# A change to a kernel

A Trainium2 kernel in Tile. Each change is traced through the code before it is run; then its result is given, and at the end why.

## The reference

~~~python
import numpy as np
import jax
import jax.numpy as jnp
def _softmax(x, axis=-1):
    return jax.nn.softmax(x, axis=axis)
def _gelu(x):
    return jax.nn.gelu(x, approximate=True)
def _silu(x):
    return jax.nn.silu(x)
def _sigmoid(x):
    return jax.nn.sigmoid(x)
def _layernorm(x, axis=-1, eps=1e-05):
    m = jnp.mean(x, axis=axis, keepdims=True)
    v = jnp.var(x, axis=axis, keepdims=True)
    return (x - m) / jnp.sqrt(v + eps)
def _scatter_add(tgt, idx, src, axis=0):
    return tgt.at[idx].add(src)
def _segment_sum(src, seg, n):
    return jax.ops.segment_sum(src, seg, n)
kernel_name = 'mk_gnn_preln_d1_gnn_r8_733625'
def setup_inputs(seed: int=0):
    np.random.seed(seed)
    _w = jnp.asarray
    def _rec_inputs():
        import jax
        import jax.numpy as jnp
        _gk = jax.random.key(seed)
        x = -0.0005963 + 1.001 * jax.random.normal(jax.random.fold_in(_gk, 1), (384, 1024), jnp.float32)
        _s = jax.random.randint(jax.random.fold_in(_gk, 2), (3072,), 0, 384, jnp.int32)
        _d = jax.random.randint(jax.random.fold_in(_gk, 3), (3072,), 0, 384, jnp.int32)
        _loop = jnp.arange(384, dtype=jnp.int32)
        src = jnp.concatenate([_s, _d, _loop])
        dst = jnp.concatenate([_d, _s, _loop])
        _o = jnp.argsort(dst, stable=True)
        src = src[_o]
        dst = dst[_o]
        edge_type_5 = jax.random.randint(jax.random.fold_in(_gk, 12), (6528,), 0, 5, jnp.int32)
        return (x, src, dst, edge_type_5)
    x, src, dst, edge_type_5 = _rec_inputs()
    def _L0_gnn_setup():
        import jax, jax.numpy as jnp
        import numpy as np
        N = 384
        E = 12288
        IN_F = 1024
        OUT_F = 1024
        H = 16
        D = OUT_F // H
        NUM_ETYPES = 4
        def _build_mask(edge_index, edge_type, edge_type_weights, dtype):
            src, dst = (edge_index[0], edge_index[1])
            w = jax.nn.softplus(edge_type_weights)
            mask = jnp.full((N, N), -jnp.inf, dtype=dtype)
            mask = mask.at[src, dst].set(w[edge_type - 1])
            diag = jnp.diagonal(mask)
            idx = jnp.arange(N)
            mask = mask.at[idx, idx].set(jnp.where(jnp.isneginf(diag), w[3], diag))
            return mask
        key = jax.random.key(seed)
        ks = jax.random.split(key, 20)
        p = lambda k, shape: jax.random.normal(k, shape, dtype=jnp.float32) * 0.02
        return {'x': jax.random.normal(ks[0], (N, IN_F), dtype=jnp.float32), 'edge_index': jax.random.randint(ks[1], (2, E), 0, N), 'edge_type': jax.random.randint(ks[2], (E,), 1, NUM_ETYPES + 1), 'edge_type_weights': jnp.ones((NUM_ETYPES,), jnp.float32) + 0.1 * jax.random.normal(ks[3], (NUM_ETYPES,), dtype=jnp.float32), 'wq': p(ks[4], (OUT_F, IN_F)), 'bq': p(ks[5], (OUT_F,)), 'wk': p(ks[6], (OUT_F, IN_F)), 'bk': p(ks[7], (OUT_F,)), 'wv': p(ks[8], (OUT_F, IN_F)), 'bv': p(ks[9], (OUT_F,)), 'wiq': p(ks[10], (OUT_F, OUT_F)), 'biq': p(ks[11], (OUT_F,)), 'wik': p(ks[12], (OUT_F, OUT_F)), 'bik': p(ks[13], (OUT_F,)), 'wiv': p(ks[14], (OUT_F, OUT_F)), 'biv': p(ks[15], (OUT_F,)), 'wo': p(ks[16], (OUT_F, OUT_F)), 'bo': p(ks[17], (OUT_F,))}
    _L0_gnn_all = _L0_gnn_setup()
    _L0_gnn_in = {k: v for k, v in _L0_gnn_all.items() if k in ('edge_type_weights', 'wq', 'bq', 'wk', 'bk', 'wv', 'bv', 'wiq', 'biq', 'wik', 'bik', 'wiv', 'biv', 'wo', 'bo')}
    del _L0_gnn_all
    return {'x': x, 'src': src, 'dst': dst, 'edge_type_5': edge_type_5, 'L0_gnn_edge_type_weights': _L0_gnn_in['edge_type_weights'], 'L0_gnn_wq': _L0_gnn_in['wq'], 'L0_gnn_bq': _L0_gnn_in['bq'], 'L0_gnn_wk': _L0_gnn_in['wk'], 'L0_gnn_bk': _L0_gnn_in['bk'], 'L0_gnn_wv': _L0_gnn_in['wv'], 'L0_gnn_bv': _L0_gnn_in['bv'], 'L0_gnn_wiq': _L0_gnn_in['wiq'], 'L0_gnn_biq': _L0_gnn_in['biq'], 'L0_gnn_wik': _L0_gnn_in['wik'], 'L0_gnn_bik': _L0_gnn_in['bik'], 'L0_gnn_wiv': _L0_gnn_in['wiv'], 'L0_gnn_biv': _L0_gnn_in['biv'], 'L0_gnn_wo': _L0_gnn_in['wo'], 'L0_gnn_bo': _L0_gnn_in['bo']}
def reference(x, src, dst, edge_type_5, L0_gnn_edge_type_weights, L0_gnn_wq, L0_gnn_bq, L0_gnn_wk, L0_gnn_bk, L0_gnn_wv, L0_gnn_bv, L0_gnn_wiq, L0_gnn_biq, L0_gnn_wik, L0_gnn_bik, L0_gnn_wiv, L0_gnn_biv, L0_gnn_wo, L0_gnn_bo):
    import jax
    import jax.numpy as jnp
    def _L0_gnn_ref(x, edge_index, edge_type, edge_type_weights, wq, bq, wk, bk, wv, bv, wiq, biq, wik, bik, wiv, biv, wo, bo):
        import jax, jax.numpy as jnp
        import numpy as np
        N = 384
        E = 12288
        IN_F = 1024
        OUT_F = 1024
        H = 16
        D = OUT_F // H
        NUM_ETYPES = 4
        def _build_mask(edge_index, edge_type, edge_type_weights, dtype):
            src, dst = (edge_index[0], edge_index[1])
            w = jax.nn.softplus(edge_type_weights)
            mask = jnp.full((N, N), -jnp.inf, dtype=dtype)
            mask = mask.at[src, dst].set(w[edge_type - 1])
            diag = jnp.diagonal(mask)
            idx = jnp.arange(N)
            mask = mask.at[idx, idx].set(jnp.where(jnp.isneginf(diag), w[3], diag))
            return mask
        q = x @ wq.T + bq
        k = x @ wk.T + bk
        v = x @ wv.T + bv
        q2 = (q @ wiq.T + biq).reshape(N, H, D).transpose(1, 0, 2)
        k2 = (k @ wik.T + bik).reshape(N, H, D).transpose(1, 0, 2)
        v2 = (v @ wiv.T + biv).reshape(N, H, D).transpose(1, 0, 2)
        mask = _build_mask(edge_index, edge_type, edge_type_weights, x.dtype)
        scale = 1.0 / np.sqrt(D).astype(np.float32)
        scores = jnp.einsum('hnd,hmd->hnm', q2, k2) * scale + mask[None]
        attn = jax.nn.softmax(scores, axis=-1)
        out = jnp.einsum('hnm,hmd->hnd', attn, v2)
        out = out.transpose(1, 0, 2).reshape(N, OUT_F)
        return out @ wo.T + bo
    edge_index = jnp.stack([src, dst])
    h = jnp.maximum(_layernorm(x, axis=-1), 0.0)
    x = x + _L0_gnn_ref(h, edge_index, edge_type_5, L0_gnn_edge_type_weights, L0_gnn_wq, L0_gnn_bq, L0_gnn_wk, L0_gnn_bk, L0_gnn_wv, L0_gnn_bv, L0_gnn_wiq, L0_gnn_biq, L0_gnn_wik, L0_gnn_bik, L0_gnn_wiv, L0_gnn_biv, L0_gnn_wo, L0_gnn_bo)
    return x
_drawn_inputs = setup_inputs
def setup_inputs(seed=0):
    import zlib
    import numpy as np
    out = dict(_drawn_inputs(seed))
    spreads = {}
    factors = {'L0_gnn_edge_type_weights': 61.398,
     'L0_gnn_wq': 8.0,
     'L0_gnn_bq': 8.0,
     'L0_gnn_wk': 8.0,
     'L0_gnn_bk': 64.0,
     'L0_gnn_bv': 7.187,
     'L0_gnn_wiq': 8.0,
     'L0_gnn_biq': 35.58,
     'L0_gnn_wik': 8.0,
     'L0_gnn_bik': 64.0,
     'L0_gnn_biv': 4.526,
     'L0_gnn_bo': 2.887}
    for name, (base, spread) in spreads.items():
        noise = np.random.default_rng([zlib.crc32(name.encode()), seed]).standard_normal(out[name].shape)
        drawn = base * np.exp(spread * noise) if base else spread * noise
        out[name] = jnp.asarray(drawn.astype(out[name].dtype))
    for name, factor in factors.items():
        out[name] = (out[name] * factor).astype(out[name].dtype)
    return out
~~~

## The kernel

This version passes the check below.

~~~python
from contextlib import ExitStack
import concourse.bass as bass
import concourse.tile as tile
from concourse import mybir
from concourse.masks import make_identity
from concourse._compat import with_exitstack
F32 = mybir.dt.float32
F32R = mybir.dt.float32r
I32 = mybir.dt.int32
AF = mybir.ActivationFunctionType
OP = mybir.AluOpType
N, D, NT, KT, NP = 384, 1024, 3, 8, 8
E = 6528
EC = E // 128
CELLS = N * N
EPS = 1e-5
@with_exitstack
def gnn_kernel(ctx: ExitStack, tc: tile.TileContext, x, edges, erows, etw, wq, wk, wv, wiq, wik, wiv, wo,
               bcol, biv, bo, out):
    nc = tc.nc
    const = ctx.enter_context(tc.tile_pool(name="const", bufs=1))
    big = ctx.enter_context(tc.tile_pool(name="big", bufs=1))
    wpool = ctx.enter_context(tc.tile_pool(name="wpool", bufs=4))
    work = ctx.enter_context(tc.tile_pool(name="work", bufs=2))
    psum = ctx.enter_context(tc.tile_pool(name="psum", bufs=2, space=bass.MemoryType.PSUM))
    dram = ctx.enter_context(tc.tile_pool(name="dram", bufs=1, space=bass.MemoryType.DRAM))
    ctx.enter_context(tc.manual_schedule())
    def bank(tag):
        return psum.tile([128, 512], F32, tag=tag, name=tag)
    def gtile(tag):
        return big.tile([128, 2, KT, N], F32R, tag=tag, name=tag)
    chunks = [("v", m) for m in range(8)] + [("q", m) for m in range(8)]
    chunks += [("iv", k) for k in range(8)] + [("k", m) for m in range(8)]
    for p in range(8):
        chunks += [("iq", p), ("ik", p)]
    chunks += [("o", k) for k in range(8)]
    W = {"v": wv, "q": wq, "k": wk, "iq": wiq, "ik": wik, "iv": wiv, "o": wo}
    raw, whl = {}, {}
    NCH = len(chunks)
    SPLIT_ENG = {}
    def load(w):
        if w >= NCH:
            return
        n, m = chunks[w]
        raw[w] = wpool.tile([128, D], F32, tag="raw", name="raw", bufs=3)
        nc.sync.dma_start(raw[w], W[n][m])
    def split(w, lo_eng=None, dst=None):
        if w >= NCH:
            return
        if dst is None:
            t = wpool.tile([128, 2, D], F32R, tag="whl", name="whl", bufs=4)
            hi, lo = t[:, 0, :], t[:, 1, :]
        else:
            hi, lo = dst
        whl[w] = (hi, lo)
        nc.scalar.activation(hi, raw[w], AF.Copy)
        (lo_eng or nc.vector).tensor_tensor(lo, raw[w], hi.bitcast(F32), OP.subtract)
    G3 = gtile("g3")
    xall = G3.bitcast(F32).rearrange("p a k n -> p (a k n)")
    xt = [xall[:, t * D:(t + 1) * D] for t in range(NT)]
    xn = [xall[:, (NT + t) * D:(NT + t + 1) * D] for t in range(NT)]
    for t in range(NT):
        nc.sync.dma_start(xt[t], x[t * 128:(t + 1) * 128, :])
    load(0)
    ert = work.tile([128, N], F32, tag="e", name="er", bufs=6)
    er = ert[:EC, :256].bitcast(I32).rearrange("p (a j) -> p a j", a=2)
    nc.sync.dma_start(er, erows)
    ed = const.tile([128, 3 * EC], I32, name="ed")
    nc.sync.dma_start(ed, edges)
    load(1)
    bc = const.tile([128, 40], F32, name="bc")
    nc.sync.dma_start(bc, bcol)
    ew = const.tile([128, 4], F32, name="ew")
    nc.sync.dma_start(ew, etw.partition_broadcast(128))
    load(2)
    ident = const.tile([128, 128], F32, name="ident")
    make_identity(nc, ident)
    upper = const.tile([128, 128], F32, name="upper")
    nc.gpsimd.memset(upper, 1.0)
    nc.gpsimd.affine_select(upper, upper, pattern=[[1, 128]], compare_op=OP.is_gt, fill=0.0, base=0,
                            channel_multiplier=-1)
    epsc = const.tile([128, 1], F32, name="epsc")
    nc.vector.memset(epsc, EPS)
    sq = const.tile([128, 1], F32, name="sq")
    nc.scalar.activation(sq, epsc, AF.Sqrt)
    hT = gtile("g1")
    lnv = [work.tile([128, 8], F32, tag="mv", name="mv", bufs=3) for _ in range(NT)]
    def ln_stats(t):
        st = work.tile([128, 2, 6], F32, tag="bn", name="bn")
        for h in range(2):
            nc.vector.bn_stats(st[:, h, :], xt[t][:, h * 512:(h + 1) * 512])
        nc.vector.bn_aggr(lnv[t][:, 0:2], st)
    def ln_sqrt(t):
        nc.scalar.activation(lnv[t][:, 3:4], lnv[t][:, 1:2], AF.Sqrt, bias=epsc)
    def ln_scale(t):
        mv = lnv[t]
        ve, sd, y, a, b, nb = (mv[:, i:i + 1] for i in range(2, 8))
        nc.vector.tensor_scalar(ve, mv[:, 1:2], EPS, None, op0=OP.add)
        nc.vector.reciprocal(y, sd)
        nc.vector.scalar_tensor_tensor(a, y, y, ve, op0=OP.mult, op1=OP.mult)
        nc.vector.tensor_scalar(a, a, -0.5, 1.5, op0=OP.mult, op1=OP.add)
        nc.vector.tensor_tensor(b, y, a, OP.mult)
        nc.vector.scalar_tensor_tensor(nb, mv[:, 0:1], -1.0, b, op0=OP.mult, op1=OP.mult)
    def ln_norm(t):
        nc.scalar.activation(xn[t], xt[t], AF.Identity, bias=lnv[t][:, 7:8], scale=lnv[t][:, 6:7])
    def ln_transpose(t):
        pss = []
        for half in range(2):
            ps = bank("st"[half])
            for j in range(4):
                k = half * 4 + j
                nc.tensor.transpose(ps[:, j * 128:(j + 1) * 128], xn[t][:, k * 128:(k + 1) * 128], ident)
            pss.append(ps)
        return pss
    def ln_hi(t, half, ps):
        hi = hT[:, 0, half * 4:half * 4 + 4, t * 128:(t + 1) * 128]
        nc.scalar.activation(hi, ps.rearrange("p (k n) -> p k n", k=4), AF.Relu)
    def ln_lo(t, half, ps):
        hi = hT[:, 0, half * 4:half * 4 + 4, t * 128:(t + 1) * 128]
        lo = hT[:, 1, half * 4:half * 4 + 4, t * 128:(t + 1) * 128]
        nc.vector.scalar_tensor_tensor(lo, ps.rearrange("p (k n) -> p k n", k=4), 0.0, hi.bitcast(F32),
                                       op0=OP.max, op1=OP.subtract)
    for i in range(36):
        ps = bank("g")
        nc.tensor.transpose(ps[:, :128], ident, ident)
    ln_stats(0)
    ln_sqrt(0)
    ln_scale(0)
    ln_stats(1)
    ln_norm(0)
    ln_sqrt(1)
    ln_scale(1)
    ln_stats(2)
    ln_sqrt(2)
    ln_norm(1)
    ln_scale(2)
    p0 = ln_transpose(0)
    ln_hi(0, 0, p0[0])
    ln_norm(2)
    ln_hi(0, 1, p0[1])
    ln_lo(0, 0, p0[0])
    ln_lo(0, 1, p0[1])
    split(0, nc.gpsimd)
    p1 = ln_transpose(1)
    ln_hi(1, 0, p1[0])
    ln_hi(1, 1, p1[1])
    ln_lo(1, 0, p1[0])
    ln_lo(1, 1, p1[1])
    p2 = ln_transpose(2)
    ln_hi(2, 0, p2[0])
    ln_hi(2, 1, p2[1])
    ln_lo(2, 0, p2[0])
    ln_lo(2, 1, p2[1])
    split(1, nc.gpsimd)
    key = const.tile([128, EC], F32, name="key")
    cnt = const.tile([128, EC], F32, name="cnt")
    val = const.tile([128, EC], F32, name="val")
    idx = const.tile([128, EC], I32, name="idx")
    w8 = const.tile([128, 12], F32, name="w8")
    tmpe = ed.bitcast(F32).rearrange("p (a c) -> p a c", a=3)
    dump = const.tile([128, 1], F32, name="dump")
    tabs = [dram.tile([CELLS + 128, 1], F32, name=f"tab{g}") for g in range(2)]
    ma = const.tile([128, NT, N], F32, name="ma")
    krow = dram.tile([EC, 128], F32, name="krow")
    PC = 17
    mbt = {}
    SPLITC = 26
    def mask_init():
        nc.vector.tensor_scalar(w8[:, 0:4], ew, 0.0, None, op0=OP.max)
        nc.vector.scalar_tensor_tensor(w8[:, 4:8], ew, -1.0, ew, op0=OP.mult, op1=OP.min)
        nc.scalar.activation(w8[:, 4:8], w8[:, 4:8], AF.Exp)
        nc.scalar.activation(w8[:, 4:8], w8[:, 4:8], AF.Ln, bias=1.0)
        nc.vector.tensor_tensor(w8[:, 4:8], w8[:, 4:8], w8[:, 0:4], OP.add)
        nc.vector.tensor_scalar(w8[:, 4:8], w8[:, 4:8], 8.0, None, op0=OP.mult)
        src, dst, ty = (tmpe[:, i, :] for i in range(3))
        nc.vector.tensor_copy(ed.bitcast(F32), ed)
        nc.vector.scalar_tensor_tensor(key, src, float(N), dst, op0=OP.mult, op1=OP.add)
        nc.vector.tensor_scalar(val, ty, 0.0, w8[:, 7:8], op0=OP.is_equal, op1=OP.mult)
        for i in range(4):
            nc.vector.tensor_scalar(src, ty, float(i + 1), w8[:, 4 + i:5 + i], op0=OP.is_equal, op1=OP.mult)
            nc.vector.tensor_tensor(val, val, src, OP.add)
        nc.gpsimd.iota(dump.bitcast(I32), pattern=[[0, 1]], base=CELLS, channel_multiplier=1)
        nc.vector.tensor_copy(w8[:, 8:9], dump.bitcast(I32))
    def key_rows():
        kr = work.tile([128, N], F32, tag="e", name="kr", bufs=6)
        kf = ert[:EC, :256].rearrange("p (a j) -> p a j", a=2)
        nc.vector.tensor_copy(kf, er)
        nc.vector.scalar_tensor_tensor(kr[:EC, :128], kf[:, 0, :], float(N), kf[:, 1, :], op0=OP.mult, op1=OP.add)
        nc.sync.dma_start(krow, kr[:EC, :128])
    rows = {}
    def key_load(g):
        t = work.tile([128, 2, NT, N], F32R, tag="pt", name="rows")
        rows[g] = t.bitcast(F32).rearrange("p a k n -> p (a k n)")[:, :PC * 128]
        nc.sync.dma_start(rows[g], krow[g * PC:(g + 1) * PC, :].rearrange("c j -> (c j)").partition_broadcast(128))
    def mask_tables():
        mbs = work.tile([128, 2, NT, N], F32R, tag="pt", name="mbs")
        mb = mbt["m"] = mbs[:, 0, :, :].bitcast(F32)
        mbt["s"] = mbs[:, 1, :, :].bitcast(I32)
        nc.vector.memset(mb, -1.0)
        nc.vector.memset(ma, -3.0e38)
        for j in range(NT):
            blk = ma[:, j, j * 128:(j + 1) * 128]
            nc.vector.tensor_scalar(blk, ident, 3.0e38, -3.0e38, op0=OP.mult, op1=OP.add)
            nc.vector.scalar_tensor_tensor(blk, ident, w8[:, 7:8], blk, op0=OP.mult, op1=OP.add)
        for g, m in enumerate((ma, mb)):
            nc.sync.dma_start(tabs[g][:CELLS, :].rearrange("(j p m) o -> p j (m o)", p=128, m=N), m)
            nc.sync.dma_start(tabs[g][CELLS:, :], m[:, 0, 0:1])
    sc_order = []
    for i in range(SPLITC):
        sc_order.append(i)
        if SPLITC + i < EC:
            sc_order.append(SPLITC + i)
    def mask_detect(c):
        g, j = divmod(c, PC)
        junk = work.tile([128, 128], mybir.dt.bfloat16, tag="junk", name="junk", bufs=1)
        nc.vector.scalar_tensor_tensor(junk, rows[g][:, j * 128:(j + 1) * 128], key[:, c:c + 1], upper,
                                       op0=OP.is_equal, op1=OP.mult, accum_out=cnt[:, c:c + 1])
    def mask_index(cs):
        t0 = tmpe[:, 0, cs]
        nc.vector.tensor_scalar(t0, key[:, cs], -1.0, w8[:, 8:9], op0=OP.mult, op1=OP.add)
        nc.vector.scalar_tensor_tensor(t0, cnt[:, cs], 0.5, t0, op0=OP.is_gt, op1=OP.mult)
        nc.vector.tensor_tensor(t0, t0, key[:, cs], OP.add)
        nc.vector.tensor_copy(idx[:, cs], t0)
    def mask_scatter(i):
        c = sc_order[i]
        nc.gpsimd.indirect_dma_start(out=tabs[0 if c < SPLITC else 1],
                                     out_offset=bass.IndirectOffsetOnAxis(ap=idx[:, c:c + 1], axis=0),
                                     in_=val[:, c:c + 1], in_offset=None)
    def mask_finish():
        for g, m in enumerate((ma, mbt["m"])):
            nc.sync.dma_start(m, tabs[g][:CELLS, :].rearrange("(j p m) o -> p j (m o)", p=128, m=N))
    def mask_select():
        nc.vector.tensor_scalar(mbt["s"], mbt["m"], 0.0, None, op0=OP.is_ge)
        nc.vector.copy_predicated(ma, mbt["s"], mbt["m"])
    def mm3(ps, lhi, llo, rhi, rlo, first, last):
        nc.tensor.matmul(ps, lhi, rhi, start=first, stop=False)
        nc.tensor.matmul(ps, lhi, rlo, start=False, stop=False)
        nc.tensor.matmul(ps, llo, rhi, start=False, stop=last)
    def colmm(ps, w, src, k):
        hi, lo = whl[w]
        mm3(ps[:, :N], hi[:, k * 128:(k + 1) * 128], lo[:, k * 128:(k + 1) * 128],
            src[:, 0, k, :], src[:, 1, k, :], k == 0, k == KT - 1)
    def evac(ps, hi, lo, bias):
        nc.scalar.activation(hi, ps[:, :N], AF.Identity, bias=bias)
        nc.vector.scalar_tensor_tensor(lo, ps[:, :N], bias, hi.bitcast(F32), op0=OP.add, op1=OP.subtract)
    w = 0
    pend = []
    def flush():
        while pend:
            pend.pop(0)()
    def slot_head(w):
        load(w + 3)
        flush()
        split(w + 2)
    def proj(src, dst, bidx, extra=None):
        nonlocal w
        for m in range(8):
            slot_head(w)
            ps = bank("g")
            for k in range(KT):
                colmm(ps, w, src, k)
            pend.append(lambda ps=ps, m=m: evac(ps, dst[:, 0, m, :], dst[:, 1, m, :],
                                                bc[:, bidx * 8 + m:bidx * 8 + m + 1]))
            if extra:
                extra(m)
            w += 1
    def extra_v(m):
        if m == 0:
            key_rows()
            key_load(0)
            key_load(1)
            mask_init()
        elif m <= 5:
            if m == 3:
                key_load(2)
            for c in range(11 * (m - 1), min(EC, 11 * m)):
                mask_detect(c)
            if m == 5:
                mask_index(slice(0, EC))
        elif m == 6:
            mask_tables()
        else:
            biv_load()
            scatters(4)
    nsc = [0]
    def scatters(n):
        for _ in range(n):
            if nsc[0] < EC:
                mask_scatter(nsc[0])
                nsc[0] += 1
    bivs = {}
    def biv_load():
        t = work.tile([128, 2, 2, N], F32R, tag="ks", name="bivt")
        bivs["b"] = t.bitcast(F32).rearrange("p a k n -> p (a k n)")[:, 0:D]
        nc.sync.dma_start(bivs["b"], biv.partition_broadcast(128))
    vT = gtile("g2")
    proj(hT, vT, 2, extra_v)
    qT = gtile("g3")
    proj(hT, qT, 0, lambda m: scatters(3))
    vhl = big.tile([128, NT, NP, 4, 64], F32R, tag="g4", name="vhl")
    accs = [bank("stasta"[i]) for i in range(6)]
    for k in range(8):
        slot_head(w)
        hi, lo = whl[w]
        for t in range(NT):
            for h in range(2):
                mm3(accs[t * 2 + h], vT[:, 0, k, t * 128:(t + 1) * 128], vT[:, 1, k, t * 128:(t + 1) * 128],
                    hi[:, h * 512:(h + 1) * 512], lo[:, h * 512:(h + 1) * 512], k == 0, k == KT - 1)
        scatters(3)
        w += 1
    def v2_evac(i):
        t, h = divmod(i, 2)
        tv = work.tile([128, 4, 2, 64], F32, tag="tv", name="tv")
        nc.vector.tensor_tensor(tv.rearrange("p a b c -> p (a b c)"), accs[i], bivs["b"][:, h * 512:(h + 1) * 512], OP.add)
        hi = vhl[:, t, h * 4:h * 4 + 4, 0:4:3, :]
        nc.scalar.activation(hi, tv, AF.Copy)
        nc.vector.tensor_tensor(vhl[:, t, h * 4:h * 4 + 4, 1:3, :], tv, hi.bitcast(F32), OP.subtract)
    def extra_k(m):
        if 0 < m <= 6:
            pend.append(lambda: v2_evac(m - 1))
        scatters(1)
        if m == 5:
            mask_finish()
        if m == 7:
            pend.append(mask_select)
    kT = gtile("g2")
    proj(hT, kT, 1, extra_k)
    flush()
    ao = gtile("g1")
    stacks = {}
    gps = {}
    def qk_done(w):
        n, p = chunks[w]
        nat = work.tile([128, 2, N], F32R, tag="nat", name="nat", bufs=2)
        evac(gps[w], nat[:, 0, :], nat[:, 1, :], bc[:, (3 if n == "iq" else 4) * 8 + p:(3 if n == "iq" else 4) * 8 + p + 1])
        nf = nat.bitcast(F32)
        if n == "iq":
            qs = work.tile([128, 2, N], F32R, tag="qs", name="qs")
            qf = qs.bitcast(F32)
            nc.sync.dma_start(qf[0:64, 0, :], nf[0:64, 0, :])
            nc.sync.dma_start(qf[64:128, 0, :], nf[0:64, 1, :])
            nc.sync.dma_start(qf[0:64, 1, :], nf[64:128, 1, :])
            nc.sync.dma_start(qf[64:128, 1, :], nf[64:128, 0, :])
            stacks["q", p] = qs
        else:
            ks = work.tile([128, 2, 2, N], F32R, tag="ks", name="ks")
            kf = ks.bitcast(F32)
            for o in range(2):
                for r in range(2):
                    nc.sync.dma_start(kf[r * 64:(r + 1) * 64, o, :, :], nf[o * 64:(o + 1) * 64, :, :])
            stacks["k", p] = ks
    def fill_qk():
        nonlocal w
        lo_sel = 0
        for p in range(8):
            for n in ("iq", "ik"):
                load(w + 3)
                if pendq:
                    pendq.pop(0)()
                split_late(w + 2)
                gps[w] = bank("g")
                src = qT if n == "iq" else kT
                for k in range(KT):
                    colmm(gps[w], w, src, k)
                    yield 3
                pendq.append(lambda w=w: qk_done(w))
                w += 1
        pendq.pop(0)()
    pendq = []
    W0 = 32
    WO = NCH - 8
    def split_late(w2):
        if w2 >= NCH:
            return
        split(w2, nc.gpsimd if w2 % 2 else None)
    otile = {}
    oacc = {}
    def wo_prep(k):
        if k < 2:
            return
        if k == 4:
            otile[0] = gtile("g3").rearrange("p a k n -> p (a k n)")
        if k == 7:
            otile[1] = gtile("g2").rearrange("p a k n -> p (a k n)")
        dst = None
        if k >= 4:
            g, b = otile[0 if k < 7 else 1], (k - 4) * 2048 if k < 7 else 0
            dst = (g[:, b:b + 1024], g[:, b + 1024:b + 2048])
        split(WO + k, None, dst)
    def omm(t, h, k):
        hi, lo = whl[WO + k]
        mm3(oacc[t, h], ao[:, 0, k, t * 128:(t + 1) * 128], ao[:, 1, k, t * 128:(t + 1) * 128],
            hi[:, h * 512:(h + 1) * 512], lo[:, h * 512:(h + 1) * 512], k == 0, k == KT - 1)
    def fill_o():
        for h in range(2):
            oacc[0, h] = bank("g")
        for k in range(7):
            if k < 6:
                wo_prep(k + 2)
            if k + 3 < 8 and k >= 0:
                load_o(k + 3)
            for h in range(2):
                omm(0, h, k)
                yield 4
    def load_o(k):
        if WO + k not in raw:
            load(WO + k)
    st_ps, es, sts, tps, pts, avs, aof = {}, {}, {}, {}, {}, {}, {}
    S = 48
    def do_S(i):
        h, t = divmod(i, 3)
        p, o = divmod(h, 2)
        qs, ks = stacks["q", p], stacks["k", p]
        ps = st_ps[i] = bank("s")
        for s in range(2):
            nc.tensor.matmul(ps[:, :N], qs[:, o, t * 128:(t + 1) * 128], ks[:, o, s, :], start=(s == 0), stop=(s == 1))
    def do_ttr(i):
        t = i % 3
        e = es[i] = work.tile([128, N], F32, tag="e", name="e", bufs=6)
        s = sts[i] = work.tile([128, 4], F32, tag="s", name="s", bufs=8)
        nc.vector.tensor_tensor_reduce(e, st_ps.pop(i)[:, :N], ma[:, t, :], -0.125, 3.0e38, OP.add, OP.min, s[:, 0:1])
    def do_exp(i):
        s = sts[i]
        nc.scalar.activation(es[i], es[i], AF.Exp, bias=s[:, 0:1], scale=-1.0, accum_out=s[:, 1:2])
    def do_norm(i):
        s = sts[i]
        nc.vector.reciprocal(s[:, 2:3], s[:, 1:2])
        nc.gpsimd.tensor_tensor(es[i], es[i], s[:, 2:3].to_broadcast([128, N]), OP.mult)
    def do_T(i):
        ps = tps[i] = bank("t")
        for k in range(3):
            nc.tensor.transpose(ps[:, k * 128:(k + 1) * 128], es[i][:, k * 128:(k + 1) * 128], ident)
    def do_pt(i):
        h, t = divmod(i, 3)
        if t == 0:
            pts[h] = work.tile([128, 2, 3, N], F32R, tag="pt", name="pt")
        hi = pts[h][:, 0, :, t * 128:(t + 1) * 128]
        lo = pts[h][:, 1, :, t * 128:(t + 1) * 128]
        pv = tps.pop(i)[:, :N].rearrange("p (k n) -> p k n", k=3)
        nc.scalar.activation(hi, pv, AF.Copy)
        nc.vector.tensor_tensor(lo, pv, hi.bitcast(F32), OP.subtract)
    def do_A(h):
        p, o = divmod(h, 2)
        ps = avs[h] = bank("a")
        for k in range(3):
            for s in range(2):
                nc.tensor.matmul(ps[:, :N], vhl[:, k, p, 2 * o:2 * o + 2, :], pts[h][:, s, k, :],
                                 start=(k == 0 and s == 0), stop=(k == 2 and s == 1))
    def do_ao(h):
        p, o = divmod(h, 2)
        if o == 0:
            aof[p] = work.tile([128, N], F32, tag="aof", name="aof")
        tmp = work.tile([128, N], F32, tag="aot", name="aot", bufs=1)
        ps = avs.pop(h)
        m, l = slice(o * 64, o * 64 + 64), slice(64 - o * 64, 128 - o * 64)
        nc.scalar.activation(tmp[m, :], ps[l, :N], AF.Copy)
        nc.vector.tensor_tensor(aof[p][m, :], ps[m, :N], tmp[m, :], OP.add)
    def do_aos(h):
        p = h // 2
        nc.scalar.activation(ao[:, 0, p, :], aof[p], AF.Copy)
        nc.gpsimd.tensor_tensor(ao[:, 1, p, :], aof[p], ao[:, 0, p, :].bitcast(F32), OP.subtract)
    LT, LA = 5, 7
    fq = fill_qk()
    fo = fill_o()
    state = {"gen": fq}
    credit = [0.0]
    def fill(n):
        credit[0] += n
        while credit[0] > 0:
            try:
                credit[0] -= next(state["gen"])
            except StopIteration:
                credit[0] = 0.0
                return
    fill(72)
    per_step = 8
    acc = 0.0
    for i in range(S + LA + 4):
        if i < 41:
            fill(per_step // 2)
        elif i == 41:
            fill(999)
            state["gen"] = fo
            wo_prep(0)
        if i >= 42:
            fill(4)
        if i < S:
            do_S(i)
        if i < 41:
            fill(per_step - per_step // 2)
        if 0 <= i - LT < S:
            do_T(i - LT)
        j = i - LA
        if j >= 2 and (j - 2) % 3 == 0 and (j - 2) // 3 < 16:
            do_A((j - 2) // 3)
        if 0 <= i - LT - 1 < S:
            do_pt(i - LT - 1)
        if 0 <= i - 1 < S:
            do_ttr(i - 1)
        if 0 <= i - 2 < S:
            do_exp(i - 2)
        if 0 <= i - 3 < S:
            do_norm(i - 3)
        if j >= 3 and (j - 3) % 3 == 0 and (j - 3) // 3 < 16:
            do_ao((j - 3) // 3)
        if j >= 4 and (j - 4) % 6 == 3:
            do_aos((j - 4) // 3)
    fill(999)
    bot = work.tile([128, 2, 2, N], F32R, tag="ks", name="bot")
    bob = bot.bitcast(F32).rearrange("p a k n -> p (a k n)")[:, 0:D]
    nc.sync.dma_start(bob, bo.partition_broadcast(128))
    xb = []
    for t in range(NT):
        r = wpool.tile([128, D], F32, tag="raw", name="raw", bufs=3)
        nc.sync.dma_start(r, x[t * 128:(t + 1) * 128, :])
        nc.gpsimd.tensor_tensor(r, r, bob, OP.add)
        xb.append(r)
    def finish(t, h):
        y = work.tile([128, 512], F32, tag="tv", name="y")
        nc.vector.tensor_tensor(y, oacc[t, h], xb[t][:, h * 512:(h + 1) * 512], OP.add)
        nc.sync.dma_start(out[t * 128:(t + 1) * 128, h * 512:(h + 1) * 512], y)
    omm(0, 0, 7)
    omm(0, 1, 7)
    finish(0, 0)
    finish(0, 1)
    for i, (t, h) in enumerate(((1, 0), (1, 1), (2, 0), (2, 1))):
        oacc[t, h] = bank("stst"[i])
        for k in range(8):
            omm(t, h, k)
        finish(t, h)
def kernel(x, src, dst, edge_type_5, L0_gnn_edge_type_weights, L0_gnn_wq, L0_gnn_bq, L0_gnn_wk, L0_gnn_bk,
           L0_gnn_wv, L0_gnn_bv, L0_gnn_wiq, L0_gnn_biq, L0_gnn_wik, L0_gnn_bik, L0_gnn_wiv, L0_gnn_biv,
           L0_gnn_wo, L0_gnn_bo):
    import numpy as np
    import concourse.bacc as bacc
    from concourse.bass_utils import run_bass_kernel_spmd
    def rows(w):
        return np.ascontiguousarray(np.asarray(w).reshape(8, 128, 8, 128).transpose(0, 3, 2, 1)).reshape(8, 128, 1024)
    def cols(w):
        return np.ascontiguousarray(np.asarray(w).T).reshape(8, 128, 1024)
    ins = {
        "x": np.asarray(x),
        "edges": np.ascontiguousarray(np.concatenate(
            [np.asarray(a).reshape(EC, 128).T for a in (src, dst, edge_type_5)], axis=1)),
        "erows": np.ascontiguousarray(np.stack([np.asarray(a).reshape(EC, 128) for a in (src, dst)], axis=1)),
        "etw": np.asarray(L0_gnn_edge_type_weights),
        "wq": rows(L0_gnn_wq), "wk": rows(L0_gnn_wk), "wv": rows(L0_gnn_wv),
        "wiq": rows(L0_gnn_wiq), "wik": rows(L0_gnn_wik),
        "wiv": cols(L0_gnn_wiv), "wo": cols(L0_gnn_wo),
        "bcol": np.ascontiguousarray(np.concatenate(
            [np.asarray(b).reshape(8, 128).T for b in (L0_gnn_bq, L0_gnn_bk, L0_gnn_bv, L0_gnn_biq, L0_gnn_bik)],
            axis=1)),
        "biv": np.asarray(L0_gnn_biv), "bo": np.asarray(L0_gnn_bo),
    }
    nc = bacc.Bacc("TRN2", target_bir_lowering=False, num_devices=1)
    arrays, args = {}, []
    for name, a in ins.items():
        arrays[f"in_{name}_dram"] = a
        args.append(nc.dram_tensor(f"in_{name}_dram", a.shape, mybir.dt.from_np(a.dtype), kind="ExternalInput").ap())
    args.append(nc.dram_tensor("out_0_dram", (N, D), F32, kind="ExternalOutput").ap())
    with tile.TileContext(nc) as tc:
        gnn_kernel(tc, *args)
    r = run_bass_kernel_spmd(nc, [arrays], core_ids=[0])
    return r.results[0]["out_0_dram"]
~~~

## The check

Each version is built for the chip and then run in the instruction-level simulator with its race detector on. The run must end, and the outputs must be finite and agree with the reference within bounds. A version can fail by a data race, a semaphore race, a deadlock, NaN or inf, wrong values, a read of memory that it has not written, or a refusal by the build. The simulator fills memory that was never written with NaN and refuses most reads of bytes that still belong to an earlier tile. Tile gives a tile its slot at its first write; tiles of one tag take their slots in the order in which the code first writes them, while other ready work may be reordered; a deadlock over slots is found when the kernel is built.

## Change 1, to the kernel above

~~~diff
--- before.py
+++ after.py
@@ -162,7 +162,6 @@
     tabs = [dram.tile([CELLS + 128, 1], F32, name=f"tab{g}") for g in range(2)]
     ma = const.tile([128, NT, N], F32, name="ma")
     krow = dram.tile([EC, 128], F32, name="krow")
-    PC = 17
     mbt = {}
     SPLITC = 26
     def mask_init():
@@ -188,32 +187,36 @@
         nc.vector.scalar_tensor_tensor(kr[:EC, :128], kf[:, 0, :], float(N), kf[:, 1, :], op0=OP.mult, op1=OP.add)
         nc.sync.dma_start(krow, kr[:EC, :128])
     rows = {}
-    def key_load(g):
-        t = work.tile([128, 2, NT, N], F32R, tag="pt", name="rows")
-        rows[g] = t.bitcast(F32).rearrange("p a k n -> p (a k n)")[:, :PC * 128]
-        nc.sync.dma_start(rows[g], krow[g * PC:(g + 1) * PC, :].rearrange("c j -> (c j)").partition_broadcast(128))
-    def mask_tables():
-        mbs = work.tile([128, 2, NT, N], F32R, tag="pt", name="mbs")
-        mb = mbt["m"] = mbs[:, 0, :, :].bitcast(F32)
-        mbt["s"] = mbs[:, 1, :, :].bitcast(I32)
-        nc.vector.memset(mb, -1.0)
-        nc.vector.memset(ma, -3.0e38)
-        for j in range(NT):
-            blk = ma[:, j, j * 128:(j + 1) * 128]
-            nc.vector.tensor_scalar(blk, ident, 3.0e38, -3.0e38, op0=OP.mult, op1=OP.add)
-            nc.vector.scalar_tensor_tensor(blk, ident, w8[:, 7:8], blk, op0=OP.mult, op1=OP.add)
-        for g, m in enumerate((ma, mb)):
-            nc.sync.dma_start(tabs[g][:CELLS, :].rearrange("(j p m) o -> p j (m o)", p=128, m=N), m)
-            nc.sync.dma_start(tabs[g][CELLS:, :], m[:, 0, 0:1])
+    PA = 9
     sc_order = []
     for i in range(SPLITC):
         sc_order.append(i)
         if SPLITC + i < EC:
             sc_order.append(SPLITC + i)
+    def parts(g):
+        return [(c0 + g * PA, min(c0 + (g + 1) * PA, c1)) for c0, c1 in ((0, SPLITC), (SPLITC, EC))]
+    def key_load(g):
+        t = work.tile([128, 2, NT, N], F32R, tag="pt", name="rows")
+        rv = t.bitcast(F32).rearrange("p a k n -> p (a k n)")
+        for s, (c0, c1) in enumerate(parts(g)):
+            dst = rv[:, s * PA * 128:(s * PA + c1 - c0) * 128]
+            for c in range(c0, c1):
+                rows[c] = rv[:, (s * PA + c - c0) * 128:(s * PA + c - c0 + 1) * 128]
+            nc.sync.dma_start(dst, krow[c0:c1, :].rearrange("c j -> (c j)").partition_broadcast(128))
+    def mask_tables():
+        neg = work.tile([128, N], F32, tag="e", name="neg", bufs=6)
+        nc.gpsimd.memset(neg, -1.0)
+        nc.gpsimd.memset(ma, -3.0e38)
+        for j in range(NT):
+            blk = ma[:, j, j * 128:(j + 1) * 128]
+            nc.vector.tensor_scalar(blk, ident, 3.0e38, -3.0e38, op0=OP.mult, op1=OP.add)
+            nc.vector.scalar_tensor_tensor(blk, ident, w8[:, 7:8], blk, op0=OP.mult, op1=OP.add)
+        for g, (m, col) in enumerate(((ma, ma[:, 0, 0:1]), (neg[:, None, :].to_broadcast([128, NT, N]), neg[:, 0:1]))):
+            nc.sync.dma_start(tabs[g][:CELLS, :].rearrange("(j p m) o -> p j (m o)", p=128, m=N), m)
+            nc.sync.dma_start(tabs[g][CELLS:, :], col)
     def mask_detect(c):
-        g, j = divmod(c, PC)
-        junk = work.tile([128, 128], mybir.dt.bfloat16, tag="junk", name="junk", bufs=1)
-        nc.vector.scalar_tensor_tensor(junk, rows[g][:, j * 128:(j + 1) * 128], key[:, c:c + 1], upper,
+        junk = work.tile([128, 128], mybir.dt.bfloat16, tag="junk", name="junk", bufs=2)
+        nc.vector.scalar_tensor_tensor(junk, rows[c], key[:, c:c + 1], upper,
                                        op0=OP.is_equal, op1=OP.mult, accum_out=cnt[:, c:c + 1])
     def mask_index(cs):
         t0 = tmpe[:, 0, cs]
@@ -227,6 +230,8 @@
                                      out_offset=bass.IndirectOffsetOnAxis(ap=idx[:, c:c + 1], axis=0),
                                      in_=val[:, c:c + 1], in_offset=None)
     def mask_finish():
+        mbs = work.tile([128, 2, NT, N], F32R, tag="pt", name="mbs")
+        mbt["m"], mbt["s"] = mbs[:, 0, :, :].bitcast(F32), mbs[:, 1, :, :].bitcast(I32)
         for g, m in enumerate((ma, mbt["m"])):
             nc.sync.dma_start(m, tabs[g][:CELLS, :].rearrange("(j p m) o -> p j (m o)", p=128, m=N))
     def mask_select():
@@ -270,18 +275,25 @@
             key_load(0)
             key_load(1)
             mask_init()
-        elif m <= 5:
-            if m == 3:
-                key_load(2)
-            for c in range(11 * (m - 1), min(EC, 11 * m)):
-                mask_detect(c)
-            if m == 5:
-                mask_index(slice(0, EC))
-        elif m == 6:
+        else:
+            detect(m)
+    def detect(s):
+        if s == 1:
             mask_tables()
-        else:
+        for i in range(5 * (s - 1), min(EC, 5 * s)):
+            mask_detect(sc_order[i])
+            if i % (2 * PA) == 2 * PA - 1 or i == EC - 1:
+                g = i // (2 * PA)
+                for c0, c1 in parts(g):
+                    mask_index(slice(c0, c1))
+                if g == 0:
+                    key_load(2)
+        if s >= 4:
+            scatters(3 if s < 8 else 2)
+        if s == 11:
             biv_load()
-            scatters(4)
+    def extra_q(m):
+        detect(8 + m)
     nsc = [0]
     def scatters(n):
         for _ in range(n):
@@ -296,7 +308,7 @@
     vT = gtile("g2")
     proj(hT, vT, 2, extra_v)
     qT = gtile("g3")
-    proj(hT, qT, 0, lambda m: scatters(3))
+    proj(hT, qT, 0, extra_q)
     vhl = big.tile([128, NT, NP, 4, 64], F32R, tag="g4", name="vhl")
     accs = [bank("stasta"[i]) for i in range(6)]
     for k in range(8):
@@ -306,7 +318,7 @@
             for h in range(2):
                 mm3(accs[t * 2 + h], vT[:, 0, k, t * 128:(t + 1) * 128], vT[:, 1, k, t * 128:(t + 1) * 128],
                     hi[:, h * 512:(h + 1) * 512], lo[:, h * 512:(h + 1) * 512], k == 0, k == KT - 1)
-        scatters(3)
+        scatters(2)
         w += 1
     def v2_evac(i):
         t, h = divmod(i, 2)
@@ -318,10 +330,9 @@
     def extra_k(m):
         if 0 < m <= 6:
             pend.append(lambda: v2_evac(m - 1))
-        scatters(1)
-        if m == 5:
+        if m == 2:
             mask_finish()
-        if m == 7:
+        if m == 6:
             pend.append(mask_select)
     kT = gtile("g2")
     proj(hT, kT, 1, extra_k)
~~~

### Trace

1. The diff, in order.
 - `PC = 17` goes. `PA = 9` arrives below.
 - `key_load` now fills a "pt" tile with two krow ranges, and `rows` is keyed by chunk.
 - `mask_tables` drops its "pt" tile for `neg` (tag "e"), uses `nc.gpsimd.memset`, and writes table 1 from a broadcast of `neg`.
 - `mask_detect` reads `rows[c]`. junk goes to bufs=2.
 - `mask_finish` allocates `mbs` (tag "pt").
 - `extra_v` hands over to `detect(m)`, and `extra_q` calls `detect(8 + m)`. `biv_load` moves to s == 11.
 - Scatter counts: 3 or 2 per `detect` step from s = 4, 2 per iv step, none in `extra_k`.
 - `mask_finish` moves to m == 2, and the queued `mask_select` to m == 6.

2. Chunk ranges. With SPLITC = 26 and EC = 51, `parts(0)` is (0,9),(26,35); `parts(1)` is (9,18),(35,44); `parts(2)` is (18,26),(44,51). These cover 18 + 18 + 15 = 51 chunks. The tile holds 2·3·384 = 2304 words per partition. The second part starts at 9·128 = 1152 and ends at most at 2304, an exact fit. In group 2 the views are 8 and 7 chunks long, and `rows[c]` uses the same base `s * PA`, so each view lies on bytes its DMA wrote.

3. Does `sc_order` match the groups? It runs 0,26,1,27,…,24,50,25. Positions 0–17 are chunks 0–8 and 26–34, equal to `parts(0)`. Positions 18–35 give `parts(1)`, and 36–50 give `parts(2)`. `mask_index` fires at i = 17 (s = 4), i = 35 (s = 8) and i = 50 (s = 11), each after every `cnt` column of its group has been written. The match holds.

4. "pt" slots, two of them. rows0 and rows1 come first. `key_load(2)` is issued at i = 17, after all 18 readers of rows0 are in the code, so the slot's release depends only on earlier Vector work. `mbs` is fourth and takes rows1's slot, last read at i = 35. `pts[0]` then takes the rows2 slot and `pts[1]` the `mbs` slot, whose last reader `mask_select` is flushed at the head of k step 7. No cycle appears: the sync queue waits on Vector detects, which need only key loads issued earlier.

5. `mask_tables` at s == 1. It reads `w8[:, 7:8]`, written in `mask_init` at m == 0, and `ident`. `neg` is the third "e" tile of six slots, after er and kr. `nc.gpsimd.memset` into SBUF is legal, since only PSUM is barred to that engine. `neg[:, None, :].to_broadcast([128, NT, N])` is a repeated DMA source with shape 128×3×384, the shape of the rearranged table. A source that repeats is permitted by the Trainium skill's DMA rules; a repeated destination is a fault. `neg[:, 0:1]` matches the 128 tail cells.

6. Are scatters ordered after the table writes and their indices? All go through tracked tiles `tabs`, `idx` and `val`. The first scatter is at s = 4, after the g = 0 index of positions 0–17. Counts reach 12 by s = 7 and 14 after s = 8, well inside 18. At s = 11 the count reaches 20, with 36 positions indexed at s = 8. Later ones follow the last index at s = 11. Every scatter that is issued has its index.

7. Are all 51 scatters issued? The call is `scatters(3 if s < 8 else 2)` under `if s >= 4`.
 - `extra_v` gives s = 4,5,6,7: 4 × 3 = 12.
 - `extra_q` gives s = 8 to 15: 8 × 2 = 16, total 28.
 - The iv loop has `scatters(2)` for 8 trips: 16, total 44.
 - `extra_k` has lost `scatters(1)`, and no other call is printed.
 
 The earlier kernel issued 4 + 24 + 24 = 52, capped by `if nsc[0] < EC` at 51. The new count stops at 44, so positions 44–50 are never scattered.

8. Which data goes missing? Positions 44 to 50 are chunks 22, 48, 23, 49, 24, 50 and 25, that is 7 × 128 = 896 of 6528 edges, about 14 %. `mask_finish` at k step m = 2 then reads back tables where those cells hold their initial values: -3.0e38 in `ma` (or w[3] on the diagonal) and -1.0 in table 1. `mask_select` copies only where the second table is ≥ 0, so nothing fills them. Cells repeated by an earlier scattered chunk would survive, but most of the 896 pairs are lost.

9. Effect. The edges are sorted by dst, so the lost ones are key columns near dst 165–195 and the last 23 or so. An absent edge gets a huge negative mask and weight zero after exp. Rows normally attend to about 17 neighbours, so many rows lose one or several. The type weights are scaled by 61.398 and the query and key weights by 8, so softmax is peaked, and losing the leading key replaces a row's output for that head. Could this give NaN? Each row keeps its diagonal at w[3] or better, so the row maximum and the sum stay finite. The error is finite and well beyond rounding.

10. Space. The growth is one 256-byte junk slot. Bytes per partition:
 - big: 4 × 24576 = 98304.
 - wpool: 12288 + 32768 = 45056.
 - work: e 9216, pt 18432, ks 12288, qs 6144, nat 6144, tv 4096, aof 3072, aot 1536, junk 512, small tiles 320: 61760.
 - const: 612 + 160 + 16 + 512 + 512 + 8 + 816 + 48 + 4 + 4608 = 7296.
 
 The total is 212416 against about 208 KiB. Rounding small tiles to 32 bytes adds about 384, reaching 212800, which still fits. The margin is thin, and the exact padding is not in the printed lines.

11. `biv_load` at s == 11 writes a "ks" slot before `v2_evac` first reads it in the k phase; two slots exist and nothing else of that tag is live. junk with two slots is write-only scratch.

12. Weighing. Slots, indices and ordering close, and the tight space sum still fits. The shortfall of seven scatters is certain on every schedule: 44 issued out of 51. The forecast is a run that ends with finite outputs that disagree with the reference.

Verdict before the run: it gives wrong values (chance of passing: 4 in 100).

### Result

The version gave wrong values.

~~~text
output 0 (384, 1024): relative error 7.471e-02 (under 2e-2 is asked for); farthest at (312, 659): 0.1966574341058731 for 0.866148829460144
~~~

## Trying a fix

Step 7 found this fault: 44 of 51 scatters are issued, so seven chunks keep the fill values. The relative error 7.471e-02 against 2e-2, farthest at (312, 659), fits those lost edges. The missing seven must precede `mask_finish`; three per iv trip supplies them.

~~~diff
--- before.py
+++ after.py
@@ -319,5 +319,5 @@
                 mm3(accs[t * 2 + h], vT[:, 0, k, t * 128:(t + 1) * 128], vT[:, 1, k, t * 128:(t + 1) * 128],
                     hi[:, h * 512:(h + 1) * 512], lo[:, h * 512:(h + 1) * 512], k == 0, k == KT - 1)
-        scatters(2)
+        scatters(3)
         w += 1
     def v2_evac(i):
~~~

The calls now allow 12 + 16 + 24 = 52 scatters, and `if nsc[0] < EC` stops them at 51. All indices are written by s == 11, before the iv loop, and `mask_finish` is issued later, in the k phase. No tile or byte is added. The remaining risk is a second, smaller value fault hidden by the lost edges; the check of ranges, order and slots shows none. Chance of passing: 95 in 100.

The patched version passed the check.

The passing run confirms that the one line was enough; the patched version was not run on a chip. The patch cures the fault: all 51 chunks are now issued before `mask_finish`. It gives up the change's thinner scatter rate in the iv loop. By the code, a rate of 3 for every s ≥ 4 in `detect` would also do, 12 + 24 + 16 = 52, though no run tested it.

## Why change 1 failed

The deciding rule is the code's own: every chunk must be scattered before the readback in `mask_finish`. The earlier kernel met it before the k phase began, with 4 + 24 + 24 = 52 calls capped at 51, so its `scatters(1)` in `extra_k` had nothing left to issue. The change adds 8 scatters in the v loop and takes 8 from the q loop and 8 from the iv loop, so the total falls from 52 to 44. A chip would run the same instructions and lose the same edges (not run).

The trace in hindsight. The forecast was right. Steps 7 and 8 decided it, and the count and the chunks they name hold. One phrase of step 9 is not supported: a scattered self-loop sets the diagonal to the weight of its own edge type, which need not be "w[3] or better"; it is finite either way, so the step's conclusion stands. The space sum of step 10 recounts to 212416, and 212800 after rounding; it rested on a padding rule not in the printed lines, and the build's acceptance settles that the tiles fit. The finite output settles step 9's question about NaN. The patched version passed with only the scatter count altered, which bears out the steps that found slots, indices and ordering sound.

To carry over. When a change redistributes a fixed amount of work over several loops through a capped counter, add up the trips of all remaining calls against the total before the first consumer; the cap hides a surplus, but nothing in the code reports a shortfall.
